# Rework of the FFN tail: base projection for block 0 moved into the last attention pair, FFN weights split early, PSUM banks ping-ponged between blocks, bias folded into matmuls

A Trainium2 kernel in raw Bass, reviewed for correctness before it was run.

## The reference

~~~python
import numpy as np
import jax
import jax.numpy as jnp
def _softmax(x, axis=-1):
    return jax.nn.softmax(x, axis=axis)
def _gelu(x):
    return jax.nn.gelu(x, approximate=True)
def _silu(x):
    return jax.nn.silu(x)
def _sigmoid(x):
    return jax.nn.sigmoid(x)
def _layernorm(x, axis=-1, eps=1e-05):
    m = jnp.mean(x, axis=axis, keepdims=True)
    v = jnp.var(x, axis=axis, keepdims=True)
    return (x - m) / jnp.sqrt(v + eps)
def _scatter_add(tgt, idx, src, axis=0):
    return tgt.at[idx].add(src)
def _segment_sum(src, seg, n):
    return jax.ops.segment_sum(src, seg, n)
kernel_name = 'mk_recurrent_d1_jaxref_r8_f07194'
def setup_inputs(seed: int=0):
    np.random.seed(seed)
    _w = jnp.asarray
    def _L0_attn_setup():
        import jax, jax.numpy as jnp
        import numpy as np
        key = jax.random.key(seed)
        ks = jax.random.split(key, 5)
        B, S, D = (1, 512, 256)
        H, Dh = (16, 128)
        scale = 1.0 / np.sqrt(D).astype(np.float32)
        return {'x': jax.random.normal(ks[0], (B, S, D), dtype=jnp.float32), 'W_K': jax.random.normal(ks[1], (H, Dh, D), dtype=jnp.float32) * scale, 'W_Q': jax.random.normal(ks[2], (H, Dh, D), dtype=jnp.float32) * scale, 'W_V': jax.random.normal(ks[3], (H, Dh, D), dtype=jnp.float32) * scale, 'W_O': jax.random.normal(ks[4], (D, H * Dh), dtype=jnp.float32) * scale}
    _L0_attn_in = _L0_attn_setup()
    def _L0_ffn_setup():
        import jax, jax.numpy as jnp
        import numpy as np
        B_, S, D = (4, 512, 256)
        OUT = 256
        E, R = (8, 16)
        ALPHA = 32.0
        SCALING = ALPHA / R
        key = jax.random.key(seed)
        ks = jax.random.split(key, 6)
        x = jax.random.normal(ks[0], (B_, S, D), dtype=jnp.float32)
        W_base = jax.random.normal(ks[1], (OUT, D), dtype=jnp.float32) * D ** (-0.5)
        b_base = jax.random.normal(ks[2], (OUT,), dtype=jnp.float32) * 0.01
        router_W = jax.random.normal(ks[3], (E, D), dtype=jnp.float32) * D ** (-0.5)
        A = jax.random.normal(ks[4], (E, R, D), dtype=jnp.float32) * D ** (-0.5)
        Bw = jax.random.normal(ks[5], (E, OUT, R), dtype=jnp.float32) * 0.02
        return {'x': x, 'W_base': W_base, 'b_base': b_base, 'router_W': router_W, 'A': A, 'Bw': Bw}
    _L0_ffn_in = _L0_ffn_setup()
    _d = {'L0_attn_x': _L0_attn_in['x'], 'L0_attn_W_K': _L0_attn_in['W_K'], 'L0_attn_W_Q': _L0_attn_in['W_Q'], 'L0_attn_W_V': _L0_attn_in['W_V'], 'L0_attn_W_O': _L0_attn_in['W_O'], 'L0_ffn_W_base': _L0_ffn_in['W_base'], 'L0_ffn_b_base': _L0_ffn_in['b_base'], 'L0_ffn_router_W': _L0_ffn_in['router_W'], 'L0_ffn_A': _L0_ffn_in['A'], 'L0_ffn_Bw': _L0_ffn_in['Bw']}
    _x0 = _d['L0_attn_x']
    _d['L0_attn_x'] = jax.random.normal(jax.random.fold_in(jax.random.key(seed), 1), (1, 2048, 256), dtype=_x0.dtype)
    del _x0
    return _d
def reference(L0_attn_x, L0_attn_W_K, L0_attn_W_Q, L0_attn_W_V, L0_attn_W_O, L0_ffn_W_base, L0_ffn_b_base, L0_ffn_router_W, L0_ffn_A, L0_ffn_Bw):
    def _L0_attn_ref(x, W_K, W_Q, W_V, W_O):
        import jax, jax.numpy as jnp
        import numpy as np
        b, pos, d_model = x.shape
        d_head = W_K.shape[1]
        k = jnp.einsum('ihd,bpd->biph', W_K, x)
        q = jnp.einsum('ihd,bpd->biph', W_Q, x)
        v = jnp.einsum('ihd,bpd->biph', W_V, x)
        scores = jnp.einsum('biph,biqh->biqp', k, q)
        mask = jnp.tril(jnp.ones((pos, pos), dtype=x.dtype))
        masked = scores * mask - jnp.float32(10000000000.0) * (1.0 - mask)
        attn = jax.nn.softmax(masked / jnp.sqrt(jnp.float32(d_head)), axis=-1)
        z = jnp.einsum('biqp,biph->biqh', attn, v)
        z_flat = jnp.transpose(z, (0, 2, 1, 3)).reshape(b, pos, -1)
        out = jnp.einsum('df,bqf->bqd', W_O, z_flat)
        return out
    def _L0_ffn_ref(x, W_base, b_base, router_W, A, Bw):
        import jax, jax.numpy as jnp
        import numpy as np
        B_, S, D = (4, 512, 256)
        OUT = 256
        E, R = (8, 16)
        ALPHA = 32.0
        SCALING = ALPHA / R
        base_out = jnp.einsum('bsd,od->bso', x, W_base) + b_base
        logits = jnp.einsum('bsd,ed->bse', jax.lax.stop_gradient(x), router_W)
        routing_probs = jax.nn.softmax(logits, axis=-1)
        expert_idx = jnp.argmax(routing_probs, axis=-1)
        onehot = jax.nn.one_hot(expert_idx, E, dtype=x.dtype)
        h = jnp.einsum('bsd,erd->bser', x, A)
        h = h * onehot[..., None]
        delta = jnp.einsum('bser,eor->bso', h, Bw)
        return base_out + delta * SCALING
    x = L0_attn_x
    xn = _layernorm(x, axis=-1)
    s = _L0_attn_ref(xn, L0_attn_W_K, L0_attn_W_Q, L0_attn_W_V, L0_attn_W_O)
    g = _silu(_L0_ffn_ref(xn, L0_ffn_W_base, L0_ffn_b_base, L0_ffn_router_W, L0_ffn_A, L0_ffn_Bw))
    x = x + s * g
    return x
_drawn_inputs = setup_inputs
def setup_inputs(seed=0):
    import zlib
    import numpy as np
    out = dict(_drawn_inputs(seed))
    spreads = {}
    factors = {'L0_ffn_b_base': 25.325}
    for name, (base, spread) in spreads.items():
        noise = np.random.default_rng([zlib.crc32(name.encode()), seed]).standard_normal(out[name].shape)
        drawn = base * np.exp(spread * noise) if base else spread * noise
        out[name] = jnp.asarray(drawn.astype(out[name].dtype))
    for name, factor in factors.items():
        out[name] = (out[name] * factor).astype(out[name].dtype)
    return out
~~~

## The kernel before

This version passed the check below.

Parts that the change does not touch are left out, as marked.

~~~python
from collections import namedtuple
from contextlib import ExitStack
import concourse.bass as bass
from concourse import mybir
ALU = mybir.AluOpType
ACT = mybir.ActivationFunctionType
AX = mybir.AxisListType.X
F32 = mybir.dt.float32
F32R = mybir.dt.float32r
BF16 = mybir.dt.bfloat16
P = 128
TB = 4
BW = TB * P
LAG = 3
PROBS = LAG + 1
SCORE_BANKS = 3
AUX_BANKS = 3
MASKED = -1.0e10
SCALING = 2.0
EPS = 1e-5
Score = namedtuple("Score", "n head g kt")
Value = namedtuple("Value", "n head g kt")
RowMax = namedtuple("RowMax", "aux head g q c last")
Project = namedtuple("Project", "aux ev which head b")
ProjectV = namedtuple("ProjectV", "aux ev b half")
SplitZ = namedtuple("SplitZ", "gi")
Sums = namedtuple("Sums", "aux gi")
Out = namedtuple("Out", "aux gi half")
Normed = namedtuple("Normed", "aux ev c b")
def number(kinds):
    plan, aux, ev = [], 0, 0
    for kind, args in kinds:
        if kind in (Normed, Project, ProjectV):
            plan.append(kind(aux, ev, *args))
            ev += 1
        elif kind in (RowMax, Sums, Out):
            plan.append(kind(aux, *args))
        else:
            plan.append(kind(*args))
            continue
        aux += 1
    return plan, aux, ev
def row_maxes(head, g, blocks=None):
    return [(RowMax, (head, g, q, c)) for c in (range(g + 1) if blocks is None else blocks) for q in range(TB)]
def mark_last(kinds):
    left = {}
# ... lines 47 to 61 left out
def plan_pair(NB, last):
    steps = [(h, g, kt) for h in range(2) for g in range(NB) for kt in range(TB * (g + 1))]
    HEAD = len(steps) // 2
    begin = [steps.index((0, g, 0)) for g in range(NB)] + [HEAD]
    jobs = []
    def add(release, deadline, *kinds):
        for kind, args in kinds:
            head = {Project: args[1], RowMax: args[0]}.get(kind, 0)
# ... lines 70 to 120 left out
    for _ in range(4):
        for j, job in enumerate(jobs):
            put(job, at[j], -1)
            best = None
            for k in range(clipped(2 * job[1]), clipped(2 * job[0] + 1) + 1):
# ... lines 126 to 129 left out
                if best is None or rise < best[0]:
                    best = (rise, k)
            at[j] = best[1]
            put(job, at[j], 1)
    filled = [[] for _ in range(slots)]
    for job, k in sorted(zip(jobs, at), key=lambda a: a[0][0]):
        filled[k].append(job[2:])
    kinds, closing = [], []
    for n, step in enumerate(steps):
        kinds += [(Score, (n, *step))] + filled[2 * n]
        m = n - LAG
        if m >= 0:
            kinds.append((Value, (m, *steps[m])))
        if closing:
            kinds.append(closing.pop(0))
        if m >= 0 and steps[m + 1][:2] != steps[m][:2]:
            gi = steps[m][0] * NB + steps[m][1]
            kinds.append((SplitZ, (gi,)))
            closing = [(Sums, (gi,)), (Out, (gi, 0)), (Out, (gi, 1))]
        kinds += filled[2 * n + 1]
    assert not closing
    for k, m in enumerate(range(len(steps) - LAG, len(steps))):
        kinds += between[k:k + 1] + [(Value, (m, *steps[m]))]
    gi = 2 * NB - 1
    kinds += [(SplitZ, (gi,))] + between[LAG:] + [(Sums, (gi,)), (Out, (gi, 0)), (Out, (gi, 1))]
    return number(mark_last(kinds))
def attention_layer(nc, x, wqk, wv, wo, ffn_w, lora_b, bias, out):
    S, D = x.shape[1], x.shape[2]
    DC = D // P
    NT, NB = S // P, S // BW
    H = wqk.shape[1]
    PAIRS = H // 2
    E = 8
    R = lora_b.shape[0] // E
    FW = D + E + E * R
    SCALE = float(P) ** -0.5
    assert DC == 2 and NT == TB * NB and H % 2 == 0 and E * R == P
    start_plan, START_AUX, START_EV = plan_start(NB)
    pair_plan, PAIR_AUX, PAIR_EV = plan_pair(NB, False)
    last_plan, LAST_AUX, LAST_EV = plan_pair(NB, True)
    TILES = 2 * TB * NB * (NB + 1) // 2
    GROUPS = 2 * NB
    with ExitStack() as ctx:
        def sb(name, shape, dt=F32):
            return ctx.enter_context(nc.sbuf_tensor(name, shape, dt))
        def sem(name):
            return ctx.enter_context(nc.semaphore(name))
        xT_hi, xT_lo = (sb(f"xT_{s}", [P, DC, S], F32R) for s in ("hi", "lo"))
        kT_hi, kT_lo = (sb(f"kT_{s}", [P, 6, BW], F32R) for s in ("hi", "lo"))
        qT_hi, qT_lo = (sb(f"qT_{s}", [P, NB, BW], F32R) for s in ("hi", "lo"))
# ... lines 180 to 213 left out
        ps = ctx.enter_context(nc.psum_tensor("ps", [P, 8, BW], F32))
# ... lines 215 to 233 left out
        probs_ready = sem("probs_ready")
        hi_ready = sem("hi_ready")
        lo_ready = sem("lo_ready")
        sum_done = sem("sum_done")
        z_full = sem("z_full")
        z_hi_ready, z_lo_ready = sem("z_hi_ready"), sem("z_lo_ready")
        cs_hi_ready, cs_lo_ready = sem("cs_hi_ready"), sem("cs_lo_ready")
        rinv_ready = sem("rinv_ready")
        ffn_in = sem("ffn_in")
        ffn_w_ready = sem("ffn_w_ready")
        base_full = sem("base_full")
        routing = sem("routing")
        routed_ready = sem("routed_ready")
        routedT = sem("routedT")
        routedT_hi, routedT_lo = sem("routedT_hi"), sem("routedT_lo")
        lora_done = sem("lora_done")
        biased = sem("biased")
        gated = sem("gated")
        x_again = [sem(f"x_again{k}") for k in range(2)]
        attended = sem("attended")
        result = sem("result")
        stored = sem("stored")
        def k_slot(head, b):
            return NB + b if head % 2 and b < 2 else b
        def columns(t):
            return P * (t.kt % TB) if t.kt // TB == t.g else 0
        def tiles_until(gi):
            return sum(TB * (k % NB + 1) for k in range(gi + 1))
        def mm3(dst, w_hi, w_lo, m_hi, m_lo, first=True, last=True):
            nc.tensor.matmul(dst, w_hi, m_hi, start=first, stop=False)
            nc.tensor.matmul(dst, w_hi, m_lo, start=False, stop=False)
            return nc.tensor.matmul(dst, w_lo, m_hi, start=False, stop=last)
        def f32(ap):
            return ap.bitcast(F32)
        def evacuated(job):
            src = aux[job.aux % AUX_BANKS]
            if isinstance(job, Normed):
                cols = slice(job.b * BW, (job.b + 1) * BW)
                return src, xT_hi[:, job.c, cols], xT_lo[:, job.c, cols]
            if isinstance(job, ProjectV):
                t = TB * job.b + 2 * job.half
                return (src.rearrange("p (t n) -> p t n", t=2), v_hi[:, t:t + 2, :], v_lo[:, t:t + 2, :])
            hi, lo = (qT_hi, qT_lo) if job.which == "q" else (kT_hi, kT_lo)
            slot = job.b if job.which == "q" else k_slot(job.head, job.b)
            return src, hi[:, slot, :], lo[:, slot, :]
        block = ctx.enter_context(nc.Block())
        @block.sync
        def _(sp):
            xt = x[0].rearrange("(b t p) d -> b p t d", p=P, t=TB)
            for b in range(NB):
                sp.dma_start(acc[:, TB * b:TB * (b + 1), :], xt[b]).then_inc(x_in[b], 16)
                if b == 0:
                    sp.dma_start(wraw[:, 0, :], wqk[:, 0, :]).then_inc(wqk_in, 16)
                    sp.dma_start(wraw[:, 1, :], wv[:, 0, :]).then_inc(wv_in, 16)
                    sp.dma_start(wraw[:, 2, :], wo[:, 0, :]).then_inc(wo_in, 16)
            def loads(i, last):
                sp.wait_ge(wqk_ready, 2 * i + 1)
                sp.dma_start(wraw[:, 0, :], wqk[:, 2 * i + 1, :] if last else
# ... lines 292 to 304 left out
            sp.wait_ge(wqk_ready, H)
            sp.wait_ge(wv_ready, PAIRS)
            sp.wait_ge(wo_ready, PAIRS)
            for c in range(DC):
                sp.dma_start(wraw[:, c, 0:FW], ffn_w[:, c, :]).then_inc(ffn_in, 16)
            sp.dma_start(wraw[:, 2, 0:D], lora_b).then_inc(ffn_in, 16)
            sp.dma_start(wraw[:, 2, D:2 * D], bias.partition_broadcast(P)).then_inc(ffn_in, 16)
            out_t = out[0].rearrange("(b t p) d -> b p t d", p=P, t=TB)
            sp.wait_ge(lo_ready, PAIRS * TILES)
            sp.wait_ge(sum_done, PAIRS * TILES)
            for b in range(NB):
                k = b % 2
                if b >= 2:
                    sp.wait_ge(result, b - 1)
                sp.dma_start(probs[:, 2 * k:2 * k + 2, :].rearrange("p a (t d) -> p (a t) d", d=D), xt[b])\
                  .then_inc(x_again[k], 16)
                if b:
                    sp.wait_ge(result, b)
                    sp.dma_start(out_t[b - 1], acc[:, TB * (b - 1):TB * b, :]).then_inc(stored, 16)
            sp.wait_ge(result, NB)
            sp.dma_start(out_t[NB - 1], acc[:, TB * (NB - 1):, :]).then_inc(stored, 16)
            sp.wait_ge(stored, 16 * NB)
        @block.gpsimd
        def _(pool):
            splits = [0]
            def split_weights(raw, hi, lo, arrived, count, nth, ready):
                pool.wait_ge(arrived, count)
                nc.gpsimd.tensor_tensor(hi, raw, zeros[:, 0:1].broadcast_to([P, raw.shape[-1]]), ALU.add)\
                  .then_inc(weight_hi, 1)
                pool.wait_ge(weight_hi, nth)
                nc.gpsimd.tensor_tensor(lo, raw, f32(hi), ALU.subtract).then_inc(ready, 1)
            def flat(t):
                return t.rearrange("p a b -> p (a b)") if len(t.shape) == 3 else t.rearrange("p a b c -> p (a b c)")
            nc.gpsimd.memset(ident[:, :], 0.0).then_inc(made, 1)
            nc.gpsimd.memset(neg_ident[:, :], 0.0).then_inc(made, 1)
            nc.gpsimd.memset(ident_bf[:, :], 0.0).then_inc(made, 1)
# ... lines 341 to 353 left out
            nc.gpsimd.affine_select(out=mask_rows[:, BW - P:], in_=mask_rows[:, BW - P:], compare_op=ALU.is_ge,
                                    fill=MASKED, base=0, pattern=[[-1, P]], channel_multiplier=1)
            nc.gpsimd.tensor_copy(ones_r[:, :], ones[:, :]).then_inc(consts, 1)
            split_weights(wraw[:, 0, :], flat(wqk_hi[:, 0]), flat(wqk_lo[:, 0]), wqk_in, 16, 1, wqk_ready)
            split_weights(wraw[:, 1, :], flat(wv_hi[:, :, :]), flat(wv_lo[:, :, :]), wv_in, 16, 2, wv_ready)
            def make_shift(job, block_no):
                pool.wait_ge(max_ready, block_no)
                k = job.g
                nc.gpsimd.tensor_tensor(
                    shift[:, k, :, :], neg_ident[:, None, :].broadcast_to([P, TB, P]),
                    rowmax[:, k, :][:, :, None].broadcast_to([P, TB, P]), ALU.mult).then_inc(shift_ready, 1)
            AHEAD = len([job for job in start_plan if isinstance(job, RowMax) and job.last])
            pool.wait_ge(aux_full, len([job for job in start_plan if isinstance(job, Normed)]))
            nc.gpsimd.memset(acc[:, :, :], 0.0).then_inc(acc_zero, 1)
            for job in start_plan:
                if isinstance(job, RowMax) and job.last:
                    make_shift(job, job.g + 1)
            def pair(i, plan, last):
                groups = AHEAD
                for job in plan:
# ... lines 374 to 379 left out
                    gi = job.head * NB + job.g
                    total, tile = colsum[:, gi % 2, :], probs[:, n % PROBS, :]
                    pool.wait_ge(probs_ready, i * TILES + n + 1)
                    if job.kt == 0:
                        if job.g == 0:
                            nc.gpsimd.tensor_tensor(total[:, 0:P], tile[:, 0:P], zeros[:, :], ALU.add)
                    elif job.kt == 1:
                        before = probs[:, (n - 1) % PROBS, :]
                        nc.gpsimd.tensor_tensor(total[:, c0:], before[:, c0:], tile[:, c0:], ALU.add)\
                          .then_inc(sum_done, 2)
                    else:
                        pool.wait_ge(sum_done, i * TILES + n)
                        nc.gpsimd.tensor_tensor(total[:, c0:], total[:, c0:], tile[:, c0:], ALU.add)\
                          .then_inc(sum_done, 1)
                    hi_no = 4 * i + 2
                    if n == 1:
                        split_weights(wraw[:, 2, :], flat(wo_hi[:, :, :]), flat(wo_lo[:, :, :]),
                                      wo_in, 16 * (i + 1), hi_no + 1, wo_ready)
                    if n == 6:
                        split_weights(wraw[:, 0, :], flat(wqk_hi[:, 1]), flat(wqk_lo[:, 1]),
                                      wqk_in, 16 * (2 * i + 2), hi_no + 2, wqk_ready)
                    if n == TILES // 2 + 6 and not last:
                        split_weights(wraw[:, 0, :], flat(wqk_hi[:, 0]), flat(wqk_lo[:, 0]),
                                      wqk_in, 16 * (2 * i + 3), hi_no + 3, wqk_ready)
                    if n == TILES // 2 + 14 and not last:
                        split_weights(wraw[:, 1, :], flat(wv_hi[:, :, :]), flat(wv_lo[:, :, :]),
                                      wv_in, 16 * (i + 2), hi_no + 4, wv_ready)
            with pool.Fori(0, PAIRS - 1) as i:
                pair(i, pair_plan, False)
            pair(PAIRS - 1, last_plan, True)
            hi_no = 4 * (PAIRS - 1) + 4
            for c in range(DC):
                split_weights(wraw[:, c, 0:FW], flat(wqk_hi[:, c])[:, 0:FW], flat(wqk_lo[:, c])[:, 0:FW],
                              ffn_in, 64, hi_no + c + 1, ffn_w_ready)
            split_weights(wraw[:, 2, 0:D], wv_hi[:, 0, :], wv_lo[:, 0, :], ffn_in, 64, hi_no + DC + 1, ffn_w_ready)
        @block.scalar
        def _(act):
            act.wait_ge(moments_done, 1)
            nc.scalar.activation(rstd[:, 1, :], rstd[:, 0, :], ACT.Sqrt).then_inc(sqrt_done, 1)
            def walk(plan, i, aux0, ev0):
                groups = 0
                for job in plan:
                    if isinstance(job, (Normed, Project, ProjectV)):
                        src, hi, _ = evacuated(job)
                        act.wait_ge(aux_full, aux0 + job.aux + 1)
                        nc.scalar.activation(hi, src, ACT.Copy).then_inc(aux_hi, 1)
                    elif isinstance(job, Score):
                        n, c0 = job.n, columns(job)
                        k = n % PROBS
                        act.wait_ge(scores_ready, i * TILES + n + 1)
                        if n >= PROBS:
                            act.wait_ge(sum_done, i * TILES + n - PROBS + 1)
                        src = st[n % SCORE_BANKS][:, c0:]
                        nc.scalar.activation(probs[:, k, c0:], src, ACT.Exp, scale=SCALE).then_inc(probs_ready, 1)
                        nc.scalar.activation(p_hi[:, k, c0:], src, ACT.Exp, scale=SCALE).then_inc(hi_ready, 1)
                    elif isinstance(job, SplitZ):
                        groups += 1
                        act.wait_ge(z_full, i * GROUPS + groups)
                        nc.scalar.activation(z_hi[:, :], zb[job.gi % 2], ACT.Copy).then_inc(z_hi_ready, 1)
                        act.wait_ge(sum_done, i * TILES + tiles_until(job.gi))
                        nc.scalar.activation(cs_hi[:, :], colsum[:, job.gi % 2, :], ACT.Copy)\
                          .then_inc(cs_hi_ready, 1)
            walk(start_plan, 0, 0, 0)
            with act.Fori(0, PAIRS - 1) as i:
                walk(pair_plan, i, START_AUX + i * PAIR_AUX, 0)
            walk(last_plan, PAIRS - 1, START_AUX + (PAIRS - 1) * PAIR_AUX, 0)
            for b in range(NB):
                act.wait_ge(routedT, b + 1)
                nc.scalar.activation(rT_hi[:, :, :].rearrange("p t n -> p (t n)"), aux[b % 2], ACT.Copy)\
                  .then_inc(routedT_hi, 1)
                act.wait_ge(biased, b + 1)
                g = gate[:, b % 2, :, :]
                nc.scalar.activation(g, g, ACT.Silu).then_inc(gated, 1)
        @block.vector
        def _(dve):
            for b in range(NB):
                dve.wait_ge(x_in[b], 16)
                for t in range(TB * b, TB * (b + 1)):
                    op = nc.vector.bn_stats(stats[:, t, :], acc[:, t, :])
            op.then_inc(normed, 1)
            dve.wait_ge(normed, 1)
            for t in range(NT):
                op = nc.vector.bn_aggr(moments[:, t, :], stats[:, t, :])
            op.then_inc(normed, 1)
            dve.wait_ge(normed, 2)
            nc.vector.tensor_scalar(rstd[:, 0, :], moments[:, :, 1], EPS, None, ALU.add).then_inc(moments_done, 1)
            dve.wait_ge(sqrt_done, 1)
            r, v = rstd[:, 2, :], rstd[:, 0, :]
            nc.vector.reciprocal(r, rstd[:, 1, :]).then_inc(normed, 1)
            dve.wait_ge(normed, 3)
            nc.vector.tensor_tensor(rstd[:, 3, :], r, r, ALU.mult).then_inc(normed, 1)
            dve.wait_ge(normed, 4)
            nc.vector.scalar_tensor_tensor(rstd[:, 4, :], rstd[:, 3, :], -0.5, v, ALU.mult, ALU.mult)\
              .then_inc(normed, 1)
            dve.wait_ge(normed, 5)
# ... lines 475 to 477 left out
            for t in range(NT):
                nc.vector.tensor_scalar(acc[:, t, :], acc[:, t, :], moments[:, t, 0:1], rstd[:, 5, t:t + 1],
                                        ALU.subtract, ALU.mult).then_inc(normed, 1)
            dve.wait_ge(consts, 1)
            def lo_part(i, n, c0):
                k = n % PROBS
                dve.wait_ge(hi_ready, i * TILES + n + 1)
                nc.vector.tensor_tensor(p_lo[:, k, c0:], probs[:, k, c0:], f32(p_hi[:, k, c0:]), ALU.subtract)\
                  .then_inc(lo_ready, 1)
            def walk(plan, i, aux0, ev0, maxima, first_groups):
                waiting, groups = [], 0
                for job in plan:
                    if isinstance(job, (Normed, Project, ProjectV)):
                        src, hi, lo = evacuated(job)
                        dve.wait_ge(aux_hi, ev0 + job.ev + 1)
                        nc.vector.tensor_tensor(lo, src, f32(hi), ALU.subtract).then_inc(aux_free, 1)
                    elif isinstance(job, RowMax):
                        src = aux[job.aux % AUX_BANKS]
                        dst = partmax[:, job.g, job.q, job.c:job.c + 1]
                        dve.wait_ge(aux_full, aux0 + job.aux + 1)
                        if job.c < job.g:
                            nc.vector.reduce_max(dst, src, axis=AX).then_inc(aux_free, 1)
                        else:
                            w = P * (job.q + 1)
                            k = job.aux % AUX_BANKS
                            nc.vector.memset(wait_slot[:, k:k + 1], 0.0)
                            nc.vector.tensor_tensor_reduce(
                                out=masked_row[:, k, 0:w], in0=src[:, 0:w], in1=mask_rows[:, BW - w:], scale=1.0,
                                scalar=-3.0e38, op0=ALU.add, op1=ALU.max, accum_out=dst).then_inc(aux_free, 1)
                        if job.last:
                            groups += 1
# ... lines 509 to 518 left out
                    elif isinstance(job, SplitZ):
# ... lines 520 to 524 left out
                        nc.vector.tensor_tensor(cs_lo[:, :], colsum[:, job.gi % 2, :], f32(cs_hi[:, :]),
                                                ALU.subtract).then_inc(cs_lo_ready, 1)
                    elif isinstance(job, Sums):
                        dve.wait_ge(aux_full, aux0 + job.aux + 1)
                        src = aux[job.aux % AUX_BANKS][:, 0:2 * TB].rearrange("p (t k) -> p t k", k=2)
                        nc.vector.reciprocal(rinv[:, job.gi % 2, :], src[:, :, 0]).then_inc(aux_free, 1)
                    elif isinstance(job, Out):
                        dve.wait_ge(aux_full, aux0 + job.aux + 1)
                        if job.half == 0:
                            sums_aux = max(j.aux for j in plan if isinstance(j, Sums) and j.gi == job.gi)
                            dve.wait_ge(aux_free, aux0 + sums_aux + 1)
                        for k in range(2):
                            q = 2 * job.half + k
                            dst = acc[:, TB * (job.gi % NB) + q, :]
                            op = nc.vector.scalar_tensor_tensor(
                                dst, aux[job.aux % AUX_BANKS][:, k * D:(k + 1) * D],
                                rinv[:, job.gi % 2, q:q + 1], dst, ALU.mult, ALU.add)
                        op.then_inc(aux_free, 1)
            walk(start_plan, 0, 0, 0, 0, 0)
            dve.wait_ge(acc_zero, 1)
            with dve.Fori(0, PAIRS - 1) as i:
                walk(pair_plan, i, START_AUX + i * PAIR_AUX, START_EV + i * PAIR_EV, 1, 0)
            walk(last_plan, PAIRS - 1, START_AUX + (PAIRS - 1) * PAIR_AUX, START_EV + (PAIRS - 1) * PAIR_EV, 1, 0)
            def bcast(ap, k):
                return ap[:, :, None].broadcast_to([P, TB, k])
            for b in range(NB):
                banks = ps[:, TB * (b % 1):TB * (b % 1) + TB, :]
                dve.wait_ge(base_full, b + 1)
                logits, step = banks[:, :, D:D + E], 6 * b
                def chain(op):
                    nonlocal step
                    step += 1
                    op.then_inc(routing, 1)
                    dve.wait_ge(routing, step)
                chain(nc.vector.reduce_max(route[:, 0, :, 0], logits, axis=AX))
                chain(nc.vector.tensor_tensor(route[:, 1], logits, bcast(route[:, 0, :, 0], E), ALU.is_equal))
                chain(nc.vector.tensor_tensor(route[:, 2], route[:, 1], rank[:, :, :], ALU.mult))
                chain(nc.vector.reduce_max(route[:, 3, :, 0], route[:, 2], axis=AX))
                chain(nc.vector.tensor_tensor(route[:, 4], route[:, 2], bcast(route[:, 3, :, 0], E), ALU.is_equal))
                chain(nc.vector.tensor_scalar(route[:, 5], route[:, 4], SCALING, None, ALU.mult))
                for t in range(TB):
                    op = nc.vector.tensor_tensor(
                        routed[:, t, :].rearrange("p (e r) -> p e r", e=E),
                        banks[:, t, D + E:FW].rearrange("p (e r) -> p e r", e=E),
                        route[:, 5, t, :][:, :, None].broadcast_to([P, E, R]), ALU.mult)
                op.then_inc(routed_ready, 1)
                dve.wait_ge(routedT_hi, b + 1)
                nc.vector.tensor_tensor(rT_lo[:, :, :].rearrange("p t n -> p (t n)"), aux[b % 2],
                                        f32(rT_hi[:, :, :].rearrange("p t n -> p (t n)")), ALU.subtract)\
                  .then_inc(routedT_lo, 1)
                dve.wait_ge(lora_done, b + 1)
                g, a = gate[:, b % 2, :, :], acc[:, TB * b:TB * (b + 1), :]
                nc.vector.tensor_tensor(g, banks[:, :, 0:D],
                                        wraw[:, 2, D:2 * D][:, None, :].broadcast_to([P, TB, D]), ALU.add)\
                  .then_inc(biased, 1)
                dve.wait_ge(gated, b + 1)
                nc.vector.tensor_tensor(a, a, g, ALU.mult).then_inc(attended, 1)
                dve.wait_ge(attended, b + 1)
                dve.wait_ge(x_again[b % 2], 16 * (b // 2 + 1))
                k = b % 2
                nc.vector.tensor_tensor(a, a, probs[:, 2 * k:2 * k + 2, :].rearrange("p a (t d) -> p (a t) d", d=D),
                                        ALU.add).then_inc(result, 1)
        @block.tensor
        def _(pe):
            pe.wait_ge(consts, 1)
            def walk(plan, i, aux0, start):
                made = {}
                for job in plan:
                    if hasattr(job, "aux"):
                        dst = aux[job.aux % AUX_BANKS]
                        if not (start and job.aux < AUX_BANKS):
                            pe.wait_ge(aux_free, aux0 + max(job.aux - AUX_BANKS + 1, 0))
                    if isinstance(job, Normed):
                        for t in range(TB):
                            tok = TB * job.b + t
                            pe.wait_ge(normed, 6 + tok + 1)
                            op = nc.tensor.transpose(dst[:, t * P:(t + 1) * P],
                                                     acc[:, tok, job.c * P:(job.c + 1) * P], ident[:, :])
                        op.then_inc(aux_full, 1)
                        made["x", 0, job.b] = job.aux
                    elif isinstance(job, Project):
                        if start:
                            pe.wait_ge(wqk_ready, 1)
                            pe.wait_ge(aux_free, aux0 + made["x", 0, job.b] + 1)
                        else:
                            pe.wait_ge(wqk_ready, 2 * i + job.head + 1)
                        w, par = "qk".index(job.which), job.head % 2
                        cols = slice(job.b * BW, (job.b + 1) * BW)
# ... lines 613 to 617 left out
                    elif isinstance(job, ProjectV):
                        pe.wait_ge(wv_ready, i + 1)
                        for t in range(2):
                            tok = TB * job.b + 2 * job.half + t
# ... lines 622 to 627 left out
                    elif isinstance(job, RowMax):
                        if (job.head, job.g, job.c) not in made:
                            made[job.head, job.g, job.c] = job.aux
                            at = max(made.get(("q", job.head, job.g), -1), made.get(("k", job.head, job.c), -1))
                            if at + 1 > 0 or not start:
                                pe.wait_ge(aux_free, aux0 + at + 1)
                        w = P * (job.q + 1) if job.c == job.g else BW
                        nc.tensor.matmul(dst[:, 0:w], qT_hi[:, job.g, job.q * P:(job.q + 1) * P],
                                         kT_hi[:, k_slot(job.head, job.c), 0:w], start=True, stop=True)\
                          .then_inc(aux_full, 1)
                    elif isinstance(job, Score):
                        n, c0 = job.n, columns(job)
                        if job.kt == 0:
                            pe.wait_ge(shift_ready, i * GROUPS + job.head * NB + job.g + 1)
                        if n >= SCORE_BANKS:
                            pe.wait_ge(hi_ready, i * TILES + n - SCORE_BANKS + 1)
                        dst = st[n % SCORE_BANKS][:, c0:]
                        slot, tile = k_slot(job.head, job.kt // TB), slice(P * (job.kt % TB), P * (job.kt % TB + 1))
                        mm3(dst, kT_hi[:, slot, tile], kT_lo[:, slot, tile], qT_hi[:, job.g, c0:],
                            qT_lo[:, job.g, c0:], True, False)
                        if job.kt // TB == job.g:
                            nc.tensor.matmul(dst[:, 0:P], ident_bf[:, :], mask_bf[:, :], start=False, stop=False)
                        nc.tensor.matmul(dst, ones_r[:, :],
                                         shift[:, job.g, :, :].rearrange("p t n -> p (t n)")[:, c0:],
                                         start=False, stop=True).then_inc(scores_ready, 1)
                    elif isinstance(job, Value):
                        n, c0 = job.n, columns(job)
                        gi, k = job.head * NB + job.g, n % PROBS
                        at = made.get(("v", 0, job.kt // TB))
                        if job.head == 0 and job.kt == TB * job.g:
                            pe.wait_ge(aux_free, aux0 + at + 1)
                        pe.wait_ge(lo_ready, i * TILES + n + 1)
                        dst = zb[gi % 2][:, c0:]
                        cols = slice(P * job.head, P * (job.head + 1))
                        op = mm3(dst, v_hi[:, job.kt, cols], v_lo[:, job.kt, cols], p_hi[:, k, c0:],
                                 p_lo[:, k, c0:], job.kt == 0, job.kt == TB * (job.g + 1) - 1)
                        if job.kt == TB * (job.g + 1) - 1:
                            op.then_inc(z_full, 1)
                    elif isinstance(job, Sums):
                        pe.wait_ge(cs_lo_ready, i * GROUPS + job.gi + 1)
                        for q in range(TB):
                            tile = slice(q * P, (q + 1) * P)
                            nc.tensor.matmul(dst[:, 2 * q:2 * q + 2], cs_hi[:, tile], ones_r[:, 0:2],
                                             start=True, stop=False)
                            op = nc.tensor.matmul(dst[:, 2 * q:2 * q + 2], cs_lo[:, tile], ones_r[:, 0:2],
                                                  start=False, stop=True)
                        op.then_inc(aux_full, 1)
                    elif isinstance(job, Out):
                        pe.wait_ge(wo_ready, i + 1)
                        pe.wait_ge(z_lo_ready, i * GROUPS + job.gi + 1)
                        for k in range(2):
                            tile = slice((2 * job.half + k) * P, (2 * job.half + k + 1) * P)
                            op = mm3(dst[:, k * D:(k + 1) * D], z_hi[:, tile], z_lo[:, tile],
                                     wo_hi[:, job.gi // NB, :], wo_lo[:, job.gi // NB, :])
                        op.then_inc(aux_full, 1)
            walk(start_plan, 0, 0, True)
            with pe.Fori(0, PAIRS - 1) as i:
                walk(pair_plan, i, START_AUX + i * PAIR_AUX, False)
            walk(last_plan, PAIRS - 1, START_AUX + (PAIRS - 1) * PAIR_AUX, False)
            pe.wait_ge(ffn_w_ready, DC + 1)
            pe.wait_ge(aux_free, START_AUX + (PAIRS - 1) * PAIR_AUX + LAST_AUX)
            for b in range(NB):
                if b:
                    pe.wait_ge(biased, b)
                for t in range(TB):
                    tok = TB * b + t
                    tile = slice(tok * P, (tok + 1) * P)
                    for c in range(DC):
                        w_hi, w_lo = (w[:, c].rearrange("p a b c -> p (a b c)")[:, 0:FW] for w in (wqk_hi, wqk_lo))
                        op = mm3(ps[:, t, 0:FW], xT_hi[:, c, tile], xT_lo[:, c, tile], w_hi, w_lo,
                                 c == 0, c == DC - 1)
                op.then_inc(base_full, 1)
                pe.wait_ge(routed_ready, b + 1)
                for t in range(TB):
                    op = nc.tensor.transpose(aux[b % 2][:, t * P:(t + 1) * P], routed[:, t, :], ident[:, :])
                op.then_inc(routedT, 1)
                pe.wait_ge(routedT_lo, b + 1)
                for t in range(TB):
                    dst = ps[:, t, 0:D]
                    for k, (a, w) in enumerate(((rT_hi, wv_hi), (rT_hi, wv_lo), (rT_lo, wv_hi))):
                        op = nc.tensor.matmul(dst, a[:, t, :], w[:, 0, :], start=False, stop=k == 2,
                                              skip_group_check=True)
                op.then_inc(lora_done, 1)
def kernel(L0_attn_x, L0_attn_W_K, L0_attn_W_Q, L0_attn_W_V, L0_attn_W_O, L0_ffn_W_base, L0_ffn_b_base,
           L0_ffn_router_W, L0_ffn_A, L0_ffn_Bw):
    import numpy as np
    import concourse.bacc as bacc
    from concourse.bass_utils import run_bass_kernel_spmd
    f = np.ascontiguousarray
    x = f(np.asarray(L0_attn_x))
    H, Dh, D = L0_attn_W_Q.shape
    DC = D // 128
    def chunked(w):
        w = np.asarray(w)
        w = w.reshape(w.shape[:-1] + (DC, 128))
        return np.moveaxis(w, (-1, -2), (0, -2))
    wqk = f(np.stack([chunked(L0_attn_W_Q), chunked(L0_attn_W_K)], axis=2)).reshape(128, H, 2 * DC * Dh)
    wv = chunked(np.asarray(L0_attn_W_V).reshape(H // 2, 2 * Dh, D))
    wv = f(wv).reshape(128, H // 2, DC * 2 * Dh)
    wo = f(np.asarray(L0_attn_W_O).reshape(D, H, Dh).transpose(2, 1, 0)).reshape(Dh, H // 2, 2 * D)
    E, R, _ = L0_ffn_A.shape
# ... lines 729 to 735 left out
    args = [nc.dram_tensor(f"{n}_dram", a.shape, mybir.dt.from_np(a.dtype), kind="ExternalInput").ap()
            for n, a in arrays.items()]
    out = nc.dram_tensor("out_dram", x.shape, mybir.dt.from_np(x.dtype), kind="ExternalOutput").ap()
# ... lines 739 to 742 left out
~~~

## The change

The serial FFN tail is to be pipelined. Pool splits the FFN weights during the last head pair, and PE computes block 0's base projection while the last attention group is being finished. The eight PSUM banks are then used as two halves, so block b+1's base matmuls run while block b is routed, transposed and given its LoRA term. The bias enters through a one-row matmul, the scaling is folded into the routing product, the transposed `routed` tile sits in the spare columns of its own block's banks, and ScalarE applies Silu straight from PSUM.

~~~diff
--- before.py
+++ after.py
@@ -26,8 +26,9 @@
 SplitZ = namedtuple("SplitZ", "gi")
 Sums = namedtuple("Sums", "aux gi")
 Out = namedtuple("Out", "aux gi half")
 Normed = namedtuple("Normed", "aux ev c b")
+Base = namedtuple("Base", "b")
 def number(kinds):
     plan, aux, ev = [], 0, 0
     for kind, args in kinds:
         if kind in (Normed, Project, ProjectV):
@@ -150,8 +151,10 @@
     assert not closing
     for k, m in enumerate(range(len(steps) - LAG, len(steps))):
         kinds += between[k:k + 1] + [(Value, (m, *steps[m]))]
     gi = 2 * NB - 1
+    if last:
+        between = [None] * LAG + [(Base, (0,))]
     kinds += [(SplitZ, (gi,))] + between[LAG:] + [(Sums, (gi,)), (Out, (gi, 0)), (Out, (gi, 1))]
     return number(mark_last(kinds))
 def attention_layer(nc, x, wqk, wv, wo, ffn_w, lora_b, bias, out):
     S, D = x.shape[1], x.shape[2]
@@ -246,9 +249,8 @@
         routed_ready = sem("routed_ready")
         routedT = sem("routedT")
         routedT_hi, routedT_lo = sem("routedT_hi"), sem("routedT_lo")
         lora_done = sem("lora_done")
-        biased = sem("biased")
         gated = sem("gated")
         x_again = [sem(f"x_again{k}") for k in range(2)]
         attended = sem("attended")
         result = sem("result")
@@ -262,8 +264,12 @@
         def mm3(dst, w_hi, w_lo, m_hi, m_lo, first=True, last=True):
             nc.tensor.matmul(dst, w_hi, m_hi, start=first, stop=False)
             nc.tensor.matmul(dst, w_hi, m_lo, start=False, stop=False)
             return nc.tensor.matmul(dst, w_lo, m_hi, start=False, stop=last)
+        def ffn_banks(b):
+            return ps[:, TB * (b % 2):TB * (b % 2 + 1), :]
+        def routed_T(b):
+            return ffn_banks(b)[:, :, BW - P:]
         def f32(ap):
             return ap.bitcast(F32)
         def evacuated(job):
             src = aux[job.aux % AUX_BANKS]
@@ -397,8 +403,16 @@
                                       wo_in, 16 * (i + 1), hi_no + 1, wo_ready)
                     if n == 6:
                         split_weights(wraw[:, 0, :], flat(wqk_hi[:, 1]), flat(wqk_lo[:, 1]),
                                       wqk_in, 16 * (2 * i + 2), hi_no + 2, wqk_ready)
+                    if last:
+                        for k, (at, raw, w_hi, w_lo) in enumerate((
+                                (6, wraw[:, 0, 0:FW], flat(wqk_hi[:, 0])[:, 0:FW], flat(wqk_lo[:, 0])[:, 0:FW]),
+                                (10, wraw[:, 2, 0:D], wv_hi[:, 0, :], wv_lo[:, 0, :]),
+                                (14, wraw[:, 2, D:2 * D], wv_hi[:, 1, :], wv_lo[:, 1, :]),
+                                (18, wraw[:, 1, 0:FW], flat(wqk_hi[:, 1])[:, 0:FW], flat(wqk_lo[:, 1])[:, 0:FW]))):
+                            if n == TILES // 2 + at:
+                                split_weights(raw, w_hi, w_lo, ffn_in, 64, hi_no + 3 + k, ffn_w_ready)
                     if n == TILES // 2 + 6 and not last:
                         split_weights(wraw[:, 0, :], flat(wqk_hi[:, 0]), flat(wqk_lo[:, 0]),
                                       wqk_in, 16 * (2 * i + 3), hi_no + 3, wqk_ready)
                     if n == TILES // 2 + 14 and not last:
@@ -406,13 +420,8 @@
                                       wv_in, 16 * (i + 2), hi_no + 4, wv_ready)
             with pool.Fori(0, PAIRS - 1) as i:
                 pair(i, pair_plan, False)
             pair(PAIRS - 1, last_plan, True)
-            hi_no = 4 * (PAIRS - 1) + 4
-            for c in range(DC):
-                split_weights(wraw[:, c, 0:FW], flat(wqk_hi[:, c])[:, 0:FW], flat(wqk_lo[:, c])[:, 0:FW],
-                              ffn_in, 64, hi_no + c + 1, ffn_w_ready)
-            split_weights(wraw[:, 2, 0:D], wv_hi[:, 0, :], wv_lo[:, 0, :], ffn_in, 64, hi_no + DC + 1, ffn_w_ready)
         @block.scalar
         def _(act):
             act.wait_ge(moments_done, 1)
             nc.scalar.activation(rstd[:, 1, :], rstd[:, 0, :], ACT.Sqrt).then_inc(sqrt_done, 1)
@@ -444,13 +453,13 @@
                 walk(pair_plan, i, START_AUX + i * PAIR_AUX, 0)
             walk(last_plan, PAIRS - 1, START_AUX + (PAIRS - 1) * PAIR_AUX, 0)
             for b in range(NB):
                 act.wait_ge(routedT, b + 1)
-                nc.scalar.activation(rT_hi[:, :, :].rearrange("p t n -> p (t n)"), aux[b % 2], ACT.Copy)\
-                  .then_inc(routedT_hi, 1)
-                act.wait_ge(biased, b + 1)
-                g = gate[:, b % 2, :, :]
-                nc.scalar.activation(g, g, ACT.Silu).then_inc(gated, 1)
+                nc.scalar.activation(rT_hi[:, :, :], routed_T(b), ACT.Copy).then_inc(routedT_hi, 1)
+                act.wait_ge(lora_done, b + 1)
+                if b >= 2:
+                    act.wait_ge(attended, b - 1)
+                nc.scalar.activation(gate[:, b % 2, :, :], ffn_banks(b)[:, :, 0:D], ACT.Silu).then_inc(gated, 1)
         @block.vector
         def _(dve):
             for b in range(NB):
                 dve.wait_ge(x_in[b], 16)
@@ -546,12 +555,12 @@
                 walk(pair_plan, i, START_AUX + i * PAIR_AUX, START_EV + i * PAIR_EV, 1, 0)
             walk(last_plan, PAIRS - 1, START_AUX + (PAIRS - 1) * PAIR_AUX, START_EV + (PAIRS - 1) * PAIR_EV, 1, 0)
             def bcast(ap, k):
                 return ap[:, :, None].broadcast_to([P, TB, k])
-            for b in range(NB):
-                banks = ps[:, TB * (b % 1):TB * (b % 1) + TB, :]
+            def route_block(b):
                 dve.wait_ge(base_full, b + 1)
-                logits, step = banks[:, :, D:D + E], 6 * b
+                banks, step = ffn_banks(b), 5 * b
+                logits = banks[:, :, D:D + E]
                 def chain(op):
                     nonlocal step
                     step += 1
                     op.then_inc(routing, 1)
@@ -560,29 +569,26 @@
                 chain(nc.vector.tensor_tensor(route[:, 1], logits, bcast(route[:, 0, :, 0], E), ALU.is_equal))
                 chain(nc.vector.tensor_tensor(route[:, 2], route[:, 1], rank[:, :, :], ALU.mult))
                 chain(nc.vector.reduce_max(route[:, 3, :, 0], route[:, 2], axis=AX))
                 chain(nc.vector.tensor_tensor(route[:, 4], route[:, 2], bcast(route[:, 3, :, 0], E), ALU.is_equal))
-                chain(nc.vector.tensor_scalar(route[:, 5], route[:, 4], SCALING, None, ALU.mult))
                 for t in range(TB):
-                    op = nc.vector.tensor_tensor(
+                    op = nc.vector.scalar_tensor_tensor(
                         routed[:, t, :].rearrange("p (e r) -> p e r", e=E),
-                        banks[:, t, D + E:FW].rearrange("p (e r) -> p e r", e=E),
-                        route[:, 5, t, :][:, :, None].broadcast_to([P, E, R]), ALU.mult)
+                        banks[:, t, D + E:FW].rearrange("p (e r) -> p e r", e=E), SCALING,
+                        route[:, 4, t, :][:, :, None].broadcast_to([P, E, R]), ALU.mult, ALU.mult)
                 op.then_inc(routed_ready, 1)
+            route_block(0)
+            for b in range(NB):
                 dve.wait_ge(routedT_hi, b + 1)
-                nc.vector.tensor_tensor(rT_lo[:, :, :].rearrange("p t n -> p (t n)"), aux[b % 2],
-                                        f32(rT_hi[:, :, :].rearrange("p t n -> p (t n)")), ALU.subtract)\
+                nc.vector.tensor_tensor(rT_lo[:, :, :], routed_T(b), f32(rT_hi[:, :, :]), ALU.subtract)\
                   .then_inc(routedT_lo, 1)
-                dve.wait_ge(lora_done, b + 1)
-                g, a = gate[:, b % 2, :, :], acc[:, TB * b:TB * (b + 1), :]
-                nc.vector.tensor_tensor(g, banks[:, :, 0:D],
-                                        wraw[:, 2, D:2 * D][:, None, :].broadcast_to([P, TB, D]), ALU.add)\
-                  .then_inc(biased, 1)
+                if b + 1 < NB:
+                    route_block(b + 1)
                 dve.wait_ge(gated, b + 1)
-                nc.vector.tensor_tensor(a, a, g, ALU.mult).then_inc(attended, 1)
+                k, a = b % 2, acc[:, TB * b:TB * (b + 1), :]
+                nc.vector.tensor_tensor(a, a, gate[:, k, :, :], ALU.mult).then_inc(attended, 1)
                 dve.wait_ge(attended, b + 1)
-                dve.wait_ge(x_again[b % 2], 16 * (b // 2 + 1))
-                k = b % 2
+                dve.wait_ge(x_again[k], 16 * (b // 2 + 1))
                 nc.vector.tensor_tensor(a, a, probs[:, 2 * k:2 * k + 2, :].rearrange("p a (t d) -> p (a t) d", d=D),
                                         ALU.add).then_inc(result, 1)
         @block.tensor
         def _(pe):
@@ -662,8 +668,12 @@
                         op = mm3(dst, v_hi[:, job.kt, cols], v_lo[:, job.kt, cols], p_hi[:, k, c0:],
                                  p_lo[:, k, c0:], job.kt == 0, job.kt == TB * (job.g + 1) - 1)
                         if job.kt == TB * (job.g + 1) - 1:
                             op.then_inc(z_full, 1)
+                    elif isinstance(job, Base):
+                        pe.wait_ge(ffn_w_ready, DC + 2)
+                        pe.wait_ge(hi_ready, PAIRS * TILES)
+                        base(job.b, range(TB))
                     elif isinstance(job, Sums):
                         pe.wait_ge(cs_lo_ready, i * GROUPS + job.gi + 1)
                         for q in range(TB):
                             tile = slice(q * P, (q + 1) * P)
@@ -679,36 +689,46 @@
                             tile = slice((2 * job.half + k) * P, (2 * job.half + k + 1) * P)
                             op = mm3(dst[:, k * D:(k + 1) * D], z_hi[:, tile], z_lo[:, tile],
                                      wo_hi[:, job.gi // NB, :], wo_lo[:, job.gi // NB, :])
                         op.then_inc(aux_full, 1)
+            def base(b, tiles):
+                for t in tiles:
+                    tok = TB * b + t
+                    tile = slice(tok * P, (tok + 1) * P)
+                    for c in range(DC):
+                        w_hi, w_lo = (w[:, c].rearrange("p a b c -> p (a b c)")[:, 0:FW] for w in (wqk_hi, wqk_lo))
+                        op = mm3(ffn_banks(b)[:, t, 0:FW], xT_hi[:, c, tile], xT_lo[:, c, tile], w_hi, w_lo,
+                                 c == 0, c == DC - 1)
+                    for w in (wv_hi, wv_lo):
+                        op = nc.tensor.matmul(ffn_banks(b)[:, t, 0:D], ones_r[0:1, :], w[0:1, 1, :],
+                                              start=False, stop=True, skip_group_check=True)
+                if t == TB - 1:
+                    op.then_inc(base_full, 1)
             walk(start_plan, 0, 0, True)
             with pe.Fori(0, PAIRS - 1) as i:
                 walk(pair_plan, i, START_AUX + i * PAIR_AUX, False)
             walk(last_plan, PAIRS - 1, START_AUX + (PAIRS - 1) * PAIR_AUX, False)
-            pe.wait_ge(ffn_w_ready, DC + 1)
             pe.wait_ge(aux_free, START_AUX + (PAIRS - 1) * PAIR_AUX + LAST_AUX)
             for b in range(NB):
-                if b:
-                    pe.wait_ge(biased, b)
-                for t in range(TB):
-                    tok = TB * b + t
-                    tile = slice(tok * P, (tok + 1) * P)
-                    for c in range(DC):
-                        w_hi, w_lo = (w[:, c].rearrange("p a b c -> p (a b c)")[:, 0:FW] for w in (wqk_hi, wqk_lo))
-                        op = mm3(ps[:, t, 0:FW], xT_hi[:, c, tile], xT_lo[:, c, tile], w_hi, w_lo,
-                                 c == 0, c == DC - 1)
-                op.then_inc(base_full, 1)
+                if b + 1 < NB:
+                    if b:
+                        pe.wait_ge(gated, b)
+                    base(b + 1, (0, 1))
                 pe.wait_ge(routed_ready, b + 1)
                 for t in range(TB):
-                    op = nc.tensor.transpose(aux[b % 2][:, t * P:(t + 1) * P], routed[:, t, :], ident[:, :])
+                    op = nc.tensor.transpose(routed_T(b)[:, t, :], routed[:, t, :], ident[:, :])
                 op.then_inc(routedT, 1)
+                if b + 1 < NB:
+                    base(b + 1, (2,))
                 pe.wait_ge(routedT_lo, b + 1)
                 for t in range(TB):
-                    dst = ps[:, t, 0:D]
+                    dst = ffn_banks(b)[:, t, 0:D]
                     for k, (a, w) in enumerate(((rT_hi, wv_hi), (rT_hi, wv_lo), (rT_lo, wv_hi))):
                         op = nc.tensor.matmul(dst, a[:, t, :], w[:, 0, :], start=False, stop=k == 2,
                                               skip_group_check=True)
                 op.then_inc(lora_done, 1)
+                if b + 1 < NB:
+                    base(b + 1, (3,))
 def kernel(L0_attn_x, L0_attn_W_K, L0_attn_W_Q, L0_attn_W_V, L0_attn_W_O, L0_ffn_W_base, L0_ffn_b_base,
            L0_ffn_router_W, L0_ffn_A, L0_ffn_Bw):
     import numpy as np
     import concourse.bacc as bacc
~~~

## The check

The check is the build for the chip, then a run in the instruction-level simulator with its race detector on. The run must end, and the outputs must be finite and agree with the reference within bounds. The ways it can end:

A. it passes
B. a data race: two accesses to the same memory (SBUF, PSUM or DRAM) that nothing orders, a PSUM bank conflict among them
C. a semaphore race: a wait that different increments can meet, or an increment or clear that is not ordered with a wait and can change what the wait sees
D. deadlock or hang: instructions wait on each other for ever, whether the build finds the cycle, the simulator stops, or the run times out
E. NaN or inf turns up in an output or on the way
F. wrong values: finite, but they differ from the reference by more than the check allows
G. a read of memory that was never written or still holds another tile's data, or an access out of bounds
H. the build refuses the kernel: no space, an operand or instruction that the hardware rules do not allow, or a check of the builder such as low-precision accumulation
I. the chip stops the program with an error

## The review, before the run

**PSUM written-bits in `ffn_banks(b)` (least trusted).** Before the change, the transposes of `routed` went to `aux[b % 2]`, outside the banks that hold the base result. Now they go to `routed_T(b)`, which is `ffn_banks(b)[:, :, BW - P:]`, columns 384..511 of the same bank `t` that holds base in columns 0..391.

The data overlap (384..391, the tail of `h`) is harmless. DVE has consumed `h` before `pe.wait_ge(routed_ready, b + 1)` lets PE transpose.

The bits are another matter. The Trainium skill's PSUM page says a matmul carrying the first flag clears the written-bits of the whole 2 KiB bank on every quadrant it writes, not only its own columns. A transpose is a matmul in a special mode. It must overwrite here, since its targets (earlier the `aux` banks, now columns 384..391) already hold matmul results. It is therefore expected to carry that flag.

For each `t` the PE sequence is:
1. Base: `c == 0` starts the group, and columns 0..391 have their bits set.
2. Two bias matmuls with `start=False` add onto 0..255, correctly.
3. The transpose into 384..511 clears the bits of 0..383 too, leaving their data.
4. LoRA, `nc.tensor.matmul(dst, a[:, t, :], w[:, 0, :], start=False, ...)` into 0..255. The first term meets clear bits and overwrites base plus bias; the other two accumulate on it.

Silu then receives only the LoRA delta. That delta is about 2 × 0.02 × √16 ≈ 0.16, against a base of order 1. The values are finite and ordered, and the gate is wrong for every block. `skip_group_check=True` silences the group check on these matmuls.

**Pool's early overwrite of `wqk_hi[:, 1]` at n = 58.** Head 1's block-3 projections read that slot. They must come before group (1,3), which starts at step 64. Pool's only order after PE is `probs_ready` for tile 58. If the planner puts Project("k", 1, 3) after Score 58, this is a race. The placement lines are not shown.

The other early splits look safe. Slot 0 at 46 follows head 0, which ends at 40. `wv` at 50 and 54 follows the last ProjectV, which is needed by about step 39.

**Counts.** `weight_hi` is 30 before the last pair, then 31, 32, and 33..36 from `hi_no + 3 + k`. `ffn_w_ready` reaches 4 = `DC + 2`. `ffn_in` is 4 × 16 = 64. `wqk_ready` reaches 16 at n = 6 of the last pair, so SP loads the FFN weights before Pool needs them at 46. `routing` takes five steps per block, matching `5 * b`. `base_full` rises once per block, only when `t == TB - 1`.

**Bank reuse.** Base(0) waits for `hi_ready` at 640, so the score banks are drained. Bank 3 is presumably `zb[0]`; its readers precede the last `lo_ready`. Banks 4..7 are free after the final `aux_free` wait. From b = 1, `gated >= b` frees the half last read by Silu, and `routedT_lo` covers DVE's read.

**Other buffers.** `routed` is rewritten only after `routedT_hi`. `rT_hi` and `rT_lo` are rewritten after `lora_done`, directly or through `gated`. `gate` is protected by `attended >= b - 1`.

**Deadlock.** Base(b+1) finishes without needing route_block(b+1), and `gated` needs only `lora_done` and, from b = 2, `attended >= b - 1`. No cycle found.

**Operands.** `scalar_tensor_tensor` has one PSUM input. The K = 1 bias matmul is well shaped, and hi plus lo of the bias is complete. Base in `plan_pair` consumes no aux number. Replacing `between` is safe provided the last pair's list was empty.

Chances: A 17%, B 14%, C 1%, D 2%, E 1%, F 60%, G 2%, H 3%, I 0%.
Forecast: F.

## The result

The version gave wrong values.

~~~text
output 0 (1, 2048, 256): relative error 3.064e-01 (under 2e-2 is asked for); farthest at (0, 3, 3): 0.6821016073226929 for -59.22929763793945
~~~

## The repair

A later version passed the same check. Against the failing version:

~~~diff
--- before.py
+++ after.py
@@ -262,19 +262,19 @@
         def tiles_until(gi):
             return sum(TB * (k % NB + 1) for k in range(gi + 1))
         def mm3(dst, w_hi, w_lo, m_hi, m_lo, first=True, last=True):
             nc.tensor.matmul(dst, w_hi, m_hi, start=first, stop=False)
             nc.tensor.matmul(dst, w_hi, m_lo, start=False, stop=False)
             return nc.tensor.matmul(dst, w_lo, m_hi, start=False, stop=last)
         def ffn_banks(b):
             return ps[:, TB * (b % 2):TB * (b % 2 + 1), :]
         def routed_T(b):
-            return ffn_banks(b)[:, :, BW - P:]
+            return ffn_banks(b + 1)[:, TB - 1, :].rearrange("p (t n) -> p t n", t=TB)
         def f32(ap):
             return ap.bitcast(F32)
         def evacuated(job):
             src = aux[job.aux % AUX_BANKS]
             if isinstance(job, Normed):
                 cols = slice(job.b * BW, (job.b + 1) * BW)
                 return src, xT_hi[:, job.c, cols], xT_lo[:, job.c, cols]
             if isinstance(job, ProjectV):
                 t = TB * job.b + 2 * job.half
@@ -703,21 +703,21 @@
                                               start=False, stop=True, skip_group_check=True)
                 if t == TB - 1:
                     op.then_inc(base_full, 1)
             walk(start_plan, 0, 0, True)
             with pe.Fori(0, PAIRS - 1) as i:
                 walk(pair_plan, i, START_AUX + i * PAIR_AUX, False)
             walk(last_plan, PAIRS - 1, START_AUX + (PAIRS - 1) * PAIR_AUX, False)
             pe.wait_ge(aux_free, START_AUX + (PAIRS - 1) * PAIR_AUX + LAST_AUX)
             for b in range(NB):
+                if b:
+                    pe.wait_ge(gated, b)
                 if b + 1 < NB:
-                    if b:
-                        pe.wait_ge(gated, b)
                     base(b + 1, (0, 1))
                 pe.wait_ge(routed_ready, b + 1)
                 for t in range(TB):
                     op = nc.tensor.transpose(routed_T(b)[:, t, :], routed[:, t, :], ident[:, :])
                 op.then_inc(routedT, 1)
                 if b + 1 < NB:
                     base(b + 1, (2,))
                 pe.wait_ge(routedT_lo, b + 1)
                 for t in range(TB):
~~~

## Which parts matter

Each of these was run through the same check:

- only the part of the repair at lines 271 to 271 (from `return ffn_banks(b)[:, :, BW - P:]`) of the failing version: failed with a data race ("PsumBankConflict: PSUM bank conflict (core 0): PE WRITE(ps) and the earlier Activation READ(ps) both use PSUM bank 3, partitions 0-31, and nothing orders them: the earlier instruction is Activation instruction #1615 and engine PE is only synchronized with Activation instructions through #1614. Two engines may not access one 2048-byte PSUM bank within the same 32-partition quadrant at the same time, reads included and whether or not their bytes overlap (here partitions 0-127 on Activation and 0-127 on PE): the bank is one single-ported RAM per partition a")
- only the part of the repair at lines 712 to 714 (from `if b + 1 < NB:`) of the failing version: gave wrong values, as before

## Why

The fault is the new home of the transposes, `return ffn_banks(b)[:, :, BW - P:]`. For token tile `t`, the transpose of `routed` writes columns 384..511 of the PSUM bank whose columns 0..391 hold the base result.

PE works on each bank of block b in this order:

1. `base` runs six matmuls into `[:, t, 0:FW]`. The first carries start, and the written-bits of 0..391 end up set.
2. Two bias matmuls with `start=False` add onto 0..255.
3. DVE reads logits and `h`. Then `pe.wait_ge(routed_ready, b + 1)` lets PE transpose into 384..511.
4. Three LoRA matmuls with `start=False` write 0..255.

The Trainium skill's PSUM page says that a matmul carrying the first flag clears the written-bits of the whole 2 KiB bank in each quadrant it writes, and leaves the data. Step 3 therefore clears the bits of 0..255 although it never addresses those columns. In step 4 the first matmul finds clear bits and overwrites base plus bias, and the next two add to that. Silu reads only the LoRA delta. This happens for all four tiles of every block.

The transpose's flag is not printed. In the passing earlier version, though, it wrote `aux` banks that earlier matmuls, and for blocks 2 and 3 its own earlier transposes, had already written, and still gave right values, so it overwrites. If it added instead, it would add `h` only to columns 384..391. That shifts the delta by roughly 0.02 × √128 ≈ 0.23 for eight tokens per tile, too little for the printed gap of about 60.

With the base gone the gate is near zero and the output falls back to about `x`. The printed 0.682 against -59.2 has that shape. Token 3 averages at most four value rows, so `s` can be large there; why (0, 3, 3) is the farthest element is not worked out here.

The repair has two parts.

- **Line 271** puts all four transposes into the last bank of the other half: bank 7 for even b, bank 3 for odd b. No accumulation is open there. `base(b + 1, (0, 1))` and `(2,)` use the other three banks of that half. `base(b + 1, (3,))` opens the bank with start only after `routedT_lo`, when ScalarE and DVE have read it. This removes the overwrite.
- **Lines 712 to 714** remove a hazard that line 271 creates. NB is 2048 / 512 = 4. In the trip b = 3 there is no next base, so the `gated` wait was skipped. `routed_T(3)` is bank 3, which Silu of block 2 reads. The latest ScalarE work that PE's waits covered, through `routedT_lo` 3 and `routed_ready` 4, was the `rT_hi` copy of block 2, the ScalarE activation just before that Silu. This fits "only synchronized with Activation instructions through #1614" against #1615. With the wait hoisted, trip 3 waits for `gated` 3. Trips 1 and 2 already waited.

The partial runs agree. Lines 712 to 714 alone left the values wrong, so adding that wait does not cure the fault. Line 271 alone stopped at the bank conflict, and both together pass. This is a cure: the final run compares values.

The early weight splits, the `Base` job, the bias matmuls, the folded scaling and Silu straight from PSUM are the same in the failing and passing versions, so none of them by itself makes the values wrong.

Not settled: the values in the run with line 271 alone, which stopped first; the transpose's flag in print; and `x`, `s` and `g` at (0, 3, 3), so the 0.3064 is not derived number by number.

## On a chip

The fault would do the same harm on a chip, silently: wrong gates and no error. This rests on the Trainium skill's PSUM page, which gives the whole-bank clearing as measured on trn2 and says that one group clearing another's bits raises no error; that the fp32 transpose carries the first flag is inferred from the code.

## The review in hindsight

The forecast was right, and so was the cause. The deciding step was to follow the written-bits as well as the bytes: "The transpose into 384..511 clears the bits of 0..383 too, leaving their data." The review had first closed the byte overlap at 384..391 as harmless, then asked what a later `start=False` matmul would find.

It also gave a reason from the code for the transpose overwriting, namely that its earlier targets in `aux` already held matmul results. The size estimate was sound too: a delta of about 0.16 against a base of order 1 means a grossly wrong gate.

The main doubt it left open was Pool's early overwrite of `wqk_hi[:, 1]` at n = 58, the one possible race it named and so the likely ground of the 14% for B. The repaired version keeps that split and passes, so it did not race in this check.

## What to carry to other kernels

When a transpose or any other starting matmul moves into a PSUM bank, list every group in that bank that will still be added to with `start=False`. Disjoint columns do not protect it, because the first flag clears the written-bits of the whole bank in the quadrants written. When scratch output is then moved to another bank, list that bank's last readers for every trip. The last trip needs particular care, since a wait guarded by "if there is a next block" is skipped there.
